# A change to a kernel

A Trainium2 kernel in raw Bass. Each change is traced through the code before it is run; then its result is given, and at the end why.

## The inputs

From the reference program:

~~~python
kernel_name = 'mk_xattn_ffn_d2_seqx_r4_952b55'
~~~

The reference program's inputs, by name, type and shape:

~~~text
x: float32 [8, 256, 256]
ctx_1024: float32 [8, 256, 256]
L0_ffn_w_gate: float32 [768, 256]
L0_ffn_w_up: float32 [768, 256]
L0_ffn_w_down: float32 [256, 768]
L1_xattn_Wq: float32 [256, 256]
L1_xattn_bq: float32 [256]
L1_xattn_Wk: float32 [256, 256]
L1_xattn_bk: float32 [256]
L1_xattn_Wv: float32 [256, 256]
L1_xattn_bv: float32 [256]
L1_xattn_Wo: float32 [256, 256]
L1_xattn_bo: float32 [256]
L1_ffn_W1: float32 [8, 256, 512]
L1_ffn_b1: float32 [8, 512]
L1_ffn_W2: float32 [8, 512, 256]
L1_ffn_b2: float32 [8, 256]
L1_ffn_Wr: float32 [256, 8]
L1_ffn_br: float32 [8]
~~~

## The kernel

This version passes the check below. Parts that the changes do not touch are left out, as marked.

~~~python
from contextlib import ExitStack
import concourse.bass as bass
from concourse import mybir
F32 = mybir.dt.float32
BF16 = mybir.dt.bfloat16
I32 = mybir.dt.int32
ALU = mybir.AluOpType
ACT = mybir.ActivationFunctionType
AX = mybir.AxisListType
RED = bass.bass_isa.ReduceOp
ds = bass.ds
P = 128
EPS = 1e-5
MASKED = -1e18
BIG = 1e18
class Count:
    def __init__(self, eng, sem):
        self.eng, self.sem, self.base, self.n = eng, sem, 0, 0
    def mark(self, ins):
        ins.then_inc(self.sem, 1)
        self.n += 1
        return self.base + self.n
    def wait(self):
        self.eng.wait_ge(self.sem, self.base + self.n)
    def enter(self, i, first, per):
        self.start = self.base + self.n
        self.base, self.n, self.per = self.start + (i - first) * per, 0, per
    def leave(self, times):
        assert self.n == self.per, self.n
        self.base, self.n = self.start + times * self.per, 0
class Steps:
    def __init__(self):
        self.base, self.n = 0, 0
# ... lines 34 to 40 left out
        self.base, self.n, self.per = self.start + i * per, 0, per
    def leave(self, times):
        assert self.n == self.per, self.n
        self.base, self.n = self.start + times * self.per, 0
def wait(eng, sem, value):
    if isinstance(value, int) and value <= 0:
        return
    eng.wait_ge(sem, value)
def build(nc, A, out):
    x, ctx_in = A["x"], A["ctx_1024"]
    B, S, D = x.shape
    T = B * S // P
    N = B * S
    H, HD = 16, D // 16
    KD = D // P
    F0 = A["L0_ffn_w_gate"].shape[0]
    KF = F0 // P
    QB = 32
# ... lines 59 to 64 left out
    with es:
        def sb(name, shape, dt=F32):
            return es.enter_context(nc.sbuf_tensor(name, shape, dt))
        def sem(name):
            return es.enter_context(nc.semaphore(name))
# ... lines 70 to 72 left out
        PS = es.enter_context(nc.psum_tensor("PS", [P, 8, 512], F32))
# ... lines 74 to 76 left out
        small = sb("small", [P, 5 * H * H])
# ... lines 78 to 99 left out
        w_in = sem("w_in")
        wa_in = sem("wa_in")
        dve_step = sem("dve_step")
        var_ready = sem("var_ready")
# ... lines 104 to 107 left out
        NS, NC = 4, 4
        ST = P * NC
        NJ = P // 8
        NBLK = NS * NJ
        NMAC = NBLK // 4
        NU = NS * 4
        ROWS = 6 * HD + 8 + H + 1
# ... lines 115 to 117 left out
        qst, kst = [[arena[:, (2 * o + par) * H * ST // 2:(2 * o + par + 1) * H * ST // 2].bitcast(BF16)
# ... lines 119 to 121 left out
        rawg = arena[:, a0:a0 + KD * F0].rearrange("p (f i) -> p f i", f=KF)
        rawu = arena[:, a0 + KD * F0:a0 + 2 * KD * F0].rearrange("p (f i) -> p f i", f=KF)
        rawd = arena[:, a0 + 2 * KD * F0:a0 + 3 * KD * F0].rearrange("p (o i) -> p o i", o=KD)
# ... lines 125 to 132 left out
        def split_words(words):
            return words.bitcast(BF16).rearrange("p (h a d) -> p h a d", h=H, a=6)
        part_buf = [split_words(wspace[:, 768 * k:768 * k + 768]) for k in range(4)]
        rest_buf = [wspace[:, 3072 + D * k:3072 + D * k + D].rearrange("p (h d) -> p h d", h=H) for k in range(4)]
        zq = [wspace[:, 4096 + D * k:4096 + D * k + D] for k in range(2)]
        sig = sb("sig", [P, 4, CH])
        work = sb("work", [P, 4 * KF * P])
        pt_more = sb("pt_more", [P, 4, S // P, S])
        prob = [sig[:, k, :] for k in range(4)]
# ... lines 142 to 147 stand in the diff
        val = [work[:, 2048 + 512 * k:2560 + 512 * k].rearrange("p (g v) -> p g v", v=QB) for k in range(2)]
        out_t = [pt_more[:].rearrange("p a b c -> p (a b c)"), zflat[:, 0:4 * ST]]
        sums = sb("sums", [P, 16])
        turned_out = small[:, 0:256].rearrange("p (i c d) -> p i c d", i=4, c=NC)
        mask_pat = sb("mask_pat", [P, 2, 8, H], BF16)
        comb = sb("comb", [P, QB], BF16)
        neg0 = sb("neg0", [P, 2, 16])
        nst0 = sb("nst0", [P, 2, 96], BF16)
        negt0 = sb("negt0", [96, 2, P], BF16)
        shift = sb("shift", [P, T])
        shift_ready = sem("shift_ready")
        pat_ready = sem("pat_ready")
        mask_ready = sem("mask_ready")
        ident_ready, select_ready = sem("ident_ready"), sem("select_ready")
        mask_in = sem("mask_in")
        zq_ready = sem("zq_ready")
        turn_done = sem("turn_done")
        h_ready, r_ready = sem("h_ready"), sem("r_ready")
        m_ready, l_ready = sem("m_ready"), sem("l_ready")
        m2_ready, k_ready, k_step = sem("m2_ready"), sem("k_ready"), sem("k_step")
        half0_ready, half1_ready = sem("half0_ready"), sem("half1_ready")
        a_scores, a_max, a_neg, a_turned, a_negt = (
            sem("a_scores"), sem("a_max"), sem("a_neg"), sem("a_turned"), sem("a_negt"))
# ... lines 171 to 182 left out
        FIRST_UNITS = 8
        MAIN_Q = [u for u in range(FIRST_UNITS, 8 * NS) if u % 2]
# ... lines 185 to 199 stand in the diff
        def wide(v, n):
            return v.unsqueeze(2).broadcast_to((P, H, n, HD))
        def half_bank(u, half):
            return 2 * (turn(u) % 4) + half if u < FIRST_UNITS else 6 + half
        def half_psum(u, half):
            return PS[0:6 * HD, half_bank(u, half), :].bitcast(BF16).rearrange("p (h n) -> p n h", h=8)
# ... lines 206 to 229 stand in the diff
                BANK7.append(("back", 4 * BACK_AT[i][0] + BACK_AT[i][1]))
        def before_on(bank, kind, k):
            n = bank.index((kind, k))
            return bank[n - 1] if n else (("half0", "half1")[bank is BANK7], FIRST_UNITS - 1)
# ... lines 234 to 262 left out
        HP = S // P
# ... lines 264 to 284 left out
        on = om[1].rearrange("p a b -> p (a b)")[:, 0:512].rearrange("p (h d) -> p h d", h=HP)
        oT = ok[0].rearrange("p a b -> p (a b)")[:, 0:512].rearrange("p (k n) -> p k n", k=KD)
        yo = ok[1].rearrange("p a b -> p (a b)")[:, 0:512].rearrange("p (h d) -> p h d", h=HP)
        select_row = sb("select_row", [96, H, P], BF16)
# ... lines 289 to 325 left out
        EARLY = T - 2 * HP
# ... lines 327 to 332 left out
        LAG = 4
# ... lines 334 to 348 left out
        def parts(w, name):
            first, n, step = (QPOS, KPOS)[w][name]
# ... lines 351 to 368 left out
        before = sb("before", [P, P])
# ... lines 370 to 379 left out
        first = sb("first", [P, T])
# ... lines 381 to 413 left out
        def turned_copy(copy, par, m, k):
            return copy(stackT[par][m // 4][:, 4 * (m % 4):4 * (m % 4) + 4, :].rearrange("p h n -> p (h n)"),
                        side[k][0:NP6, :].bitcast(BF16))
        @block.gpsimd
# ... lines 418 to 441 stand in the diff
                g.wait()
            g.mark(pool.affine_select(out=comb[:, HD:HD + 1], in_=comb[:, HD:HD + 1], compare_op=ALU.not_equal,
                                      fill=1.0, base=-(ROWS - 1), pattern=[[0, 1]], channel_multiplier=1))
            g.mark(pool.memset(magic[:], MAGIC))
            for k in range(2):
                g.mark(pool.affine_select(out=select_pat[:], in_=select_pat[:], compare_op=ALU.not_equal, fill=1.0,
                                          base=-32 * k, pattern=[[-1, H]], channel_multiplier=1))
                g.wait()
            pool.nop(nofuse=True).then_inc(pat_ready, 1)
            def query_mid(u):
                pool.wait_ge(r_ready, nth(u) + 1)
                pool.tensor_copy(part(u, "mid"), wide(rest_buf[slot(u)], 2)).then_inc(m2_ready, 1)
# ... lines 454 to 459 left out
            g.mark(pool.affine_select(out=before[:], in_=before[:], compare_op=ALU.is_ge, fill=0.0, base=-1,
                                      pattern=[[1, P]], channel_multiplier=-1))
# ... lines 462 to 471 left out
            def weight_chunk(k):
                if k == 0:
                    pool.wait_ge(scale_set, 1)
                chunk = raw[:, GC * k:GC * k + GC, :]
                each = [v[:, GC * k:GC * k + GC].unsqueeze(2).broadcast_to((P, GC, QB)) for v in (winv, wscale)]
                wq.mark(pool.tensor_tensor(chunk, chunk, each[0], ALU.mult))
                wq.wait()
                wq.mark(pool.tensor_scalar(chunk, chunk, MAGIC, 1.0, ALU.add, ALU.mult))
                wq.wait()
                wq.mark(pool.tensor_scalar(chunk, chunk, -MAGIC, 1.0, ALU.add, ALU.mult))
                wq.wait()
                pool.tensor_tensor(chunk, chunk, each[1], ALU.mult).then_inc(w_ready, 1)
            ks = Count(pool, k_step)
            def key_parts0(u):
# ... lines 486 to 492 stand in the diff
                ks.mark(pool.tensor_tensor(rest_, src, part(u, "high")[:, :, 0, :], ALU.subtract))
                ks.wait()
                ks.mark(pool.tensor_copy(part(u, "mid"), wide(rest_, 2)))
# ... lines 496 to 508 stand in the diff
                                          RED.absmax).then_inc(gall_ready, 1)
            all_max(0, 0)
            all_max(1, 1)
            def gate_int(cc, f, u):
                pool.wait_ge(gm_ready, u + 1)
                apart(pool)
                pool.tensor_scalar(gq[f], gq[f], -MAGIC, 1.0, ALU.add, ALU.mult).then_inc(gk_ready, 1)
            def sixteen(f, u):
# ... lines 517 to 519 left out
                pool.tensor_scalar(sg, sg, 65536.0, MAGIC, ALU.mult, ALU.add).then_inc(pool_step, 1)
                pool.wait_ge(pool_step, u + 1)
                apart(pool)
                pool.tensor_scalar(sg, sg, -MAGIC, 1.0, ALU.add, ALU.mult).then_inc(n_ready, 1)
# ... lines 524 to 550 left out
            steps = Steps(), Steps()
# ... lines 552 to 593 left out
        @block.sync
        def _(sp):
# ... lines 596 to 614 stand in the diff
                sp.dma_start(bqk[:, k, :], A["L1_xattn_" + name].partition_broadcast(P)).then_inc(b_in, 16)
            for k, name in enumerate(("bv", "bo")):
                sp.dma_start(bvo[:, k, :], A["L1_xattn_" + name].partition_broadcast(P)).then_inc(b_in, 16)
            sp.dma_start(Wr[:], A["L1_ffn_Wr"].rearrange("(k p) e -> p k e", p=P)).then_inc(b_in, 16)
            sp.dma_start(brB[:], A["L1_ffn_br"].partition_broadcast(P)).then_inc(b_in, 16)
            sp.wait_ge(zero_set, 1)
# ... lines 621 to 623 left out
            def load_ctx(b, par):
                if not (isinstance(b, int) and b < 2):
                    sp.wait_ge(pe7, ctx_turned(b - 2))
                sp.dma_start(ct[par], ctx_dram[:, ds(HP * b, HP), :]).then_inc(ct_in[par], 16)
            sp.wait_ge(x2_done, T)
# ... lines 629 to 632 left out
            sp.dma_start(W1, w1_dram).then_inc(e_in, 16)
            sp.dma_start(W2, w2_dram).then_inc(e_in, 16)
# ... lines 635 to 668 left out
        def _(act):
            def first_deviation(k, a, b):
                act.wait_ge(var_ready, k)
                act.activation(rstd[:, a:b], var[:, a:b], ACT.Sqrt).then_inc(sd_ready, 1)
            def z_of(u):
# ... lines 674 to 680 stand in the diff
                   .then_inc(zq_ready, 1)
# ... lines 682 to 688 stand in the diff
                    act.wait_ge(c_in[sn], 16)
                src = zq[k % 2] if o else C[:, NC * sn + k, :]
                act.copy(part(u, "high"), wide(src.rearrange("p (h d) -> p h d", h=H), 3)).then_inc(h_ready, 1)
            def mid0(u):
                act.wait_ge(r_ready, nth(u) + 1)
                act.copy(part(u, "mid"), wide(rest_buf[slot(u)], 2)).then_inc(m_ready, 1)
            def take_half0(u):
                sn = u // 8
                act.wait_ge(turn_done, 2 * turn(u) + 1)
                wait(act, a_second, NJ * (sn - 1))
                wait(act, v_done, 4 * (sn - 1))
                act.copy(half_stack(u, 0), half_psum(u, 0)).then_inc(half0_ready, 1)
            def exp(b):
                act.wait_ge(a_second, b + 1)
                wait(act, a_weighed, b - 3)
                act.activation(prob[b % 4], PS[:, 2 + b % 2, :], ACT.Exp, scale=float(HD) ** -0.5).then_inc(a_exp, 1)
            def take_values(m):
                act.wait_ge(v_done, m + 1)
                wait(act, a_weighed, 4 * (m - 1))
                act.copy(val[m % 2].rearrange("p g v -> p (g v)"), PS[:, 6, :]).then_inc(v_ready, 1)
            def take_out(m):
                act.wait_ge(a_weighed, 4 * m + 4)
                wait(act, back_done, 4 * (m // 4 - 1))
                act.copy(out_t[m // 4 % 2][:, ST * (m % 4):ST * (m % 4) + ST], PS[:, 4 + m % 2, :])\
                   .then_inc(out_ready, 1)
            def copy_weights(n):
                act.wait_ge(wt_done, n + 1)
                act.copy(weight_group(n), PS[:, 6, :]).then_inc(wt_copied, 1)
            for u in (0, 2, 4, 6):
                high0(u)
            first_deviation(1, 0, 4)
# ... lines 720 to 727 left out
            take_half0(0)
            z_of(5)
            high0(5)
# ... lines 731 to 759 stand in the diff
                act.copy(zT[:, :, h * 2 * P:(h + 1) * 2 * P],
# ... lines 761 to 809 left out
            product(0, 1)
# ... lines 811 to 817 stand in the diff
            def side_step(step, v, par):
                k = BANK[step]
                n = steps[k].next()
                if step == "turn z":
                    act.wait_ge(pe6, n)
                    act.copy(zTb, side[0].rearrange("p (k n) -> p k n", k=KD)).then_inc(ev6, 1)
                elif step == "turn ctx":
                    act.wait_ge(pe7, n)
                    act.copy(cTb, side[1].rearrange("p (k n) -> p k n", k=KD)).then_inc(ev7, 1)
                elif step == "turn out":
                    act.wait_ge(pe7, n)
                    act.copy(oT, side[1].rearrange("p (k n) -> p k n", k=KD)).then_inc(ev7, 1)
                elif step.startswith("rows"):
                    act.wait_ge(pe7, n)
                    act.copy(zr[int(step[5:]) % 2], side[1].rearrange("p (k n) -> p k n", k=KD)).then_inc(ev7, 1)
                elif step.startswith("parts") and k == 1:
                    act.wait_ge(pe7, n)
                    turned_copy(act.copy, par, int(step[6:]), 1).then_inc(ev7, 1)
            def high_parts(h):
                act.wait_ge(ev6, steps[0].now())
                act.wait_ge(ev7, steps[1].now())
                act.copy(parts(0, "high")[:, H * h:H * (h + 1)], qkf[:, 0, h].rearrange("p (j d) -> p j d", d=HD)
                         .unsqueeze(2).broadcast_to((P, H, 3, HD))).then_inc(high_ready, 1)
            def mid_parts(v):
                act.wait_ge(rest_ready, 2 * v + 1)
                act.copy(parts(0, "mid"), rest[:, 0:512].rearrange("p (j d) -> p j d", d=HD)
                         .unsqueeze(2).broadcast_to((P, HP * H, 2, HD))).then_inc(mid_ready, 1)
            def deviation(k, a=0, b=T):
                act.wait_ge(var_ready, k)
                act.activation(rstd[:, a:b], var[:, a:b], ACT.Sqrt).then_inc(sd_ready, 1)
            def exp(b, h):
# ... lines 849 to 851 left out
                act.activation(PT[h % NPT], st_bank[h % 2], ACT.Exp, scale=float(HD) ** -0.5).then_inc(e_done, 1)
            def take_half(b, half):
                act.wait_ge(pv_done, H * b + 8 * (half + 1))
                act.copy(OT[:, 2 * half:2 * half + 2, :].rearrange("p g n -> p (g n)"), PS[:, 4 + half, :])\
                   .then_inc(ot_ready, 1)
            def round_(v, par, before=True, after=True):
                for h in range(H):
                    b, _, hb = lagged(v, par, h, LAG)
                    if h == 4 and before:
                        take_half(v - 1, 1)
# ... lines 862 to 868 stand in the diff
                        high_parts(h - 3)
# ... lines 870 to 873 left out
            for step in FIRST:
                side_step(step, 0, 0)
                if step == "project 1":
                    for h in range(HP):
                        high_parts(h)
                    act.copy(parts(1, "high"), qkf[:, 1].rearrange("p h (j d) -> p (h j) d", d=HD).unsqueeze(2)
                             .broadcast_to((P, HP * H, 3, HD))).then_inc(k_high, 1)
                    mid_parts(0)
                    act.wait_ge(rest_ready, 2)
                    act.copy(parts(1, "mid"), rest[:, 512:1024].rearrange("p (j d) -> p j d", d=HD)
                             .unsqueeze(2).broadcast_to((P, HP * H, 2, HD))).then_inc(k_mid, 1)
            round_(0, 0, before=False)
            with act.Fori(0, B // 2 - 1) as i:
# ... lines 887 to 890 left out
                for k in range(2):
                    steps[k].leave(B // 2 - 1)
            round_(B - 1, 1, after=False)
            for h in range(H - LAG, H):
                exp(B - 1, h)
# ... lines 896 to 902 stand in the diff
                act.wait_ge(et_done, j + 1)
                wait(act, h_done, j - 1)
                act.copy(ezT[par], PS[:, par, 0:D].rearrange("p (k n) -> p k n", k=KD)).then_inc(et_copied, 1)
# ... lines 906 to 922 left out
        def _(dve):
            st = Count(dve, dve_step)
            def norm_stats(k, a=0, b=T):
                st.wait()
                mean_, tmp_, var_, rstd_ = mean[:, a:b], tmp[:, a:b], var[:, a:b], rstd[:, a:b]
                st.mark(dve.tensor_tensor(mean_, stats[:, a:b, 1], stats[:, a:b, 4], ALU.add))
                st.mark(dve.tensor_tensor(tmp_, stats[:, a:b, 1], stats[:, a:b, 4], ALU.subtract))
                st.mark(dve.tensor_tensor(var_, stats[:, a:b, 2], stats[:, a:b, 5], ALU.add))
                st.wait()
                st.mark(dve.tensor_tensor(tmp_, tmp_, tmp_, ALU.mult))
                st.mark(dve.tensor_scalar(mean_, mean_, 0.5, None, ALU.mult))
                st.mark(dve.tensor_scalar(var_, var_, 1.0 / D, EPS, ALU.mult, ALU.add))
                st.wait()
                dve.scalar_tensor_tensor(out=var_, in0=tmp_, scalar=0.25, in1=var_, op0=ALU.mult,
                                         op1=ALU.add).then_inc(var_ready, 1)
                dve.wait_ge(sd_ready, k)
                st.mark(dve.reciprocal(rstd_, rstd_))
                st.wait()
                st.mark(dve.tensor_tensor(tmp_, rstd_, rstd_, ALU.mult))
                st.wait()
                st.mark(dve.tensor_tensor(tmp_, tmp_, var_, ALU.mult))
                st.wait()
                st.mark(dve.tensor_scalar(tmp_, tmp_, -0.5, 1.5, ALU.mult, ALU.add))
                st.wait()
                st.mark(dve.tensor_tensor(rstd_, rstd_, tmp_, ALU.mult))
                st.wait()
# ... lines 949 to 962 left out
            st.mark(dve.transpose(ramp_t[:, 0:QB], ramp[:, 0:QB]))
            st.wait()
            st.mark(dve.tensor_tensor(ramp_t[:, QB:QB + 1], ramp_t[:, 0:1], ramp_t[:, QB:QB + 1], ALU.add))
            st.wait()
# ... lines 967 to 972 stand in the diff
                        first_bn(t)
                norm_stats(k, a, b)
                dve.scalar_tensor_tensor(out=shift[:, a:b], in0=mean[:, a:b], scalar=-1.0, in1=rstd[:, a:b],
                                         op0=ALU.mult, op1=ALU.mult).then_inc(shift_ready, 1)
            def first_bn(t):
                if t % 4 == 0:
                    dve.wait_ge(x_in[t // 4], 16)
                st.mark(dve.bn_stats(stats[:, t, :], X[:, t, :]))
            def rest_of(u):
                sn, k, o = split(u)
                dve.wait_ge(h_ready, nth(u) + 1)
                src = zq[k % 2] if o else C[:, NC * sn + k, :]
                dve.tensor_tensor(rest_buf[slot(u)], src.rearrange("p (h d) -> p h d", h=H), part(u, "high")[:, :, 0, :],
                                  ALU.subtract).then_inc(r_ready, 1)
            def low(u):
                if u % 2 == 0:
                    dve.wait_ge(m_ready, nth(u) + 1)
                else:
                    dve.wait_ge(m2_ready, u // 2 + 1)
                dve.wait_ge(r_ready, nth(u) + 1)
                dve.tensor_tensor(part(u, "low")[:, :, 0, :], rest_buf[slot(u)], part(u, "mid")[:, :, 0, :], ALU.subtract)\
                   .then_inc(l_ready, 1)
            def take_half1(u):
                sn = u // 8
                dve.wait_ge(turn_done, 2 * turn(u) + 2)
                wait(dve, a_second, NJ * (sn - 1))
                wait(dve, v_done, 4 * (sn - 1))
                dve.tensor_copy(half_stack(u, 1), half_psum(u, 1)).then_inc(half1_ready, 1)
# ... lines 1001 to 1014 left out
            def take_back(sn, qq):
                k = 4 * sn + qq
                dve.wait_ge(back_done, k + 1)
                o = PS[:, back_bank(sn, qq), :].rearrange("p (i c v) -> p i c v", i=4, c=NC)
                den_ = sums[:].rearrange("p (i c) -> p i c", i=4)
                st.mark(dve.reciprocal(den_, o[:, :, :, HD]))
                st.wait()
                dve.tensor_tensor(turned_out, o[:, :, :, 0:HD], den_.unsqueeze(3).broadcast_to((P, 4, NC, HD)), ALU.mult)                   .then_inc(back_ready, 1)
                dve.wait_ge(back_ready, k + 1)
                xq = X[:, NC * sn:NC * sn + NC, 64 * qq:64 * qq + 64].rearrange("p c (i d) -> p i c d", i=4)
                dve.tensor_tensor(xq, xq, turned_out, ALU.add).then_inc(x1_ready, 1)
            def bn(t):
                dve.wait_ge(x1_ready, 4 * (t // NC + 1))
# ... lines 1028 to 1036 left out
            low(6)
            take_half1(0)
            rest_of(3)
            low(1)
# ... lines 1041 to 1081 stand in the diff
                    st.wait()
# ... lines 1083 to 1092 stand in the diff
                bn(t)
            for qq in range(4):
# ... lines 1095 to 1101 stand in the diff
                    dve.wait_ge(z_ready, t + 1)
                    st.mark(dve.tensor_reduce(amax[:, 0, t // 4:t // 4 + 1], Zall[:, t - 3:t + 1, :], AX.XY, ALU.max,
                                              apply_absolute_value=True))
            st.wait()
            def quant_scale(k, slot, n, factor=None):
                dve.tensor_reduce(gmax[:, slot:slot + 1], amax[:, slot, 0:n], AX.X, ALU.max).then_inc(amax_ready, 1)
# ... lines 1108 to 1146 left out
            def up_step(cc, f, u, before=True):
                late = cc if f > 2 else cc - 1, (f - 3) % KF, u - 3
# ... lines 1149 to 1204 left out
            def product_int(i, par):
# ... lines 1206 to 1208 left out
                dve.tensor_scalar(ok[par], om[par], MAGIC, None, ALU.subtract).then_inc(ok_ready, 1)
            def residual(t, par):
                dve.wait_ge(down_done, t + 1)
                dve.scalar_tensor_tensor(out=x_tile(t), in0=PS[:, 6 + par, 0:D], scalar=qs[:, 8:9], in1=x_tile(t),
                                         op0=ALU.mult, op1=ALU.add).then_inc(x2_done, 1)
# ... lines 1214 to 1218 left out
            with dve.Fori(1, T // 2) as i:
# ... lines 1220 to 1222 left out
                product_int(i, 1)
                residual(2 * i, 0)
# ... lines 1225 to 1231 stand in the diff
            def zs(b):
                wait(dve, pe6, steps[0].now())
# ... lines 1234 to 1281 left out
            def rest_parts(v, w):
                dve.wait_ge(high_ready, HP * (v + 1)) if w == 0 else dve.wait_ge(k_high, v + 1)
                dve.tensor_tensor(both[:, 32 * w:32 * w + 32, :], qkf[:, w].rearrange("p h (j d) -> p (h j) d", d=HD),
                                  stack[:, w, :, 2, :], ALU.subtract).then_inc(rest_ready, 1)
            def low_parts(v, w):
                dve.wait_ge((mid_ready, k_mid)[w], v + 1)
                dve.wait_ge(rest_ready, 2 * v + 1 + w)
                dve.tensor_tensor(parts(w, "low")[:, :, 0, :], both[:, 32 * w:32 * w + 32, :],
                                  stack[:, w, :, 5, :], ALU.subtract).then_inc(low_ready, 1)
# ... lines 1291 to 1293 left out
            def max_parts(v, g):
# ... lines 1295 to 1299 left out
                dve.tensor_tensor(part[1], m, part[0], ALU.subtract).then_inc(neg_ready, 1)
            def route_row(t):
                normalise(t, Z[:, t, :]).then_inc(zr_ready, 1)
            def round_(v, par, before=True, after=True):
                for h in range(H):
                    row_max(v, h)
# ... lines 1306 to 1312 stand in the diff
                    if h % LAG == LAG - 1:
                        max_parts(v, g)
                    todo = planned(h, before, after)
                    first = len(todo) - 1 if h % LAG == LAG - 1 else len(todo)
                    first = max(first, 0)
# ... lines 1318 to 1337 left out
            with dve.Fori(0, B // 2 - 1) as i:
# ... lines 1339 to 1344 left out
                for k in range(2):
                    steps[k].leave(B // 2 - 1)
# ... lines 1347 to 1353 stand in the diff
                side_step(step, 0, 0)
            dve.wait_ge(ev6, steps[0].now())
# ... lines 1356 to 1366 left out
            dve.tensor_tensor(onehot, iota_e[:].unsqueeze(1).broadcast_to((P, T, E)),
                              first[:].unsqueeze(2).broadcast_to((P, T, E)), ALU.is_equal).then_inc(onehot_ready, 1)
# ... lines 1369 to 1478 left out
        def _(pe):
            def bank_free(bank, kind, k):
                kind, k = before_on(bank, kind, k)
                if kind == "half0":
                    pe.wait_ge(half0_ready, k + 1)
                elif kind == "half1":
                    pe.wait_ge(half1_ready, k + 1)
                elif kind == "values":
# ... lines 1487 to 1492 stand in the diff
                bank_free(BANK6, "weights", n)
                if n == 0:
# ... lines 1495 to 1500 left out
            def prepare(u):
                if u < FIRST_UNITS or u % 2:
                    pe.wait_ge(l_ready, nth(u) + 1)
                else:
# ... lines 1505 to 1511 stand in the diff
                    for h in range(8):
                        ins = pe.transpose(bank[:, P * h:P * h + P],
                                           part_buf[slot(u)][:, 8 * half + h].rearrange("p a d -> p (a d)"), identb[:])
                    ins.then_inc(turn_done, 1)
            def where(b):
                return b // NJ, b // NJ % 2, b % NJ
            def scores(b):
                sn, par, j = where(b)
                if j == 0:
# ... lines 1521 to 1539 stand in the diff
                        ins = pe.matmul(PS[:, 6, QB * (4 * k + c):QB * (4 * k + c) + QB], group(kst[par], c, j),
                                        comb[0:ROWS, :], start=True, stop=True)
                ins.then_inc(v_done, 1)
            def scores_less_max(b):
# ... lines 1544 to 1549 stand in the diff
                    dst = PS[:, 2 + b % 2, P * c:P * c + P]
                    pe.matmul(dst, group(kst[par], c, j), group(qst[par], c, j), start=True, stop=False)
                    ins = pe.matmul(dst, select_row[:, 4 * (b % 4) + c, :], negt0[:, m % 2, :], start=False, stop=True)
# ... lines 1553 to 1564 left out
            def turn_back(sn, qq):
                if sn < NS - 1:
                    bank_free(BANK7, "back", 4 * sn + qq)
                elif qq == 1:
                    pe.wait_ge(wt_copied, len(WEIGHTS_AT))
                else:
                    pe.wait_ge(back_ready, 4 * sn + (qq - 1 if qq else 0))
                pe.wait_ge(out_ready, 4 * (sn + 1))
                by_head = out_t[sn % 2].rearrange("p (n q) -> p q n", q=H)
                for k in range(4):
# ... lines 1575 to 1584 stand in the diff
                if 0 <= i - S2_LAG < NBLK:
                    scores_less_max(i - S2_LAG)
                if i % 4 == 0 and 4 <= i <= NBLK:
# ... lines 1588 to 1640 left out
            steps = Steps(), Steps()
# ... lines 1642 to 1742 left out
            def round_(v, par, loads, before=True, after=True):
                for h in range(H):
# ... lines 1745 to 1750 left out
                    first = 1 if h == LAG - 1 else len(todo)
# ... lines 1752 to 1859 left out
~~~

## The check

Each version is built for the chip and then run in the instruction-level simulator with its race detector on. The run must end, and the outputs must be finite and agree with the reference within bounds. A version can fail by a data race, a semaphore race, a deadlock, NaN or inf, wrong values, a read of memory that it has not written, or a refusal by the build. The simulator fills memory that was never written with NaN and refuses most reads of bytes that still belong to an earlier tile. The race detector takes semaphore waits and drains, with what follows from them, as order. Queue order serves between TensorE's matmuls and transposes, except in the row-tile case below; on another engine it does not order a compute instruction's write after an earlier compute instruction's read, whatever the distance. It also counts as data races, when nothing orders them, two engines on one PSUM bank and 32-partition quadrant, reads included; two matmuls from different row tiles of one tiling mode into one bank and quadrant; and two Pool instructions in which different Q7 cores both read or both write the same 16 partitions, the cores being counted from each operand's start partition. A wait on an engine's compute instruction covers its earlier compute instructions. Most reads of SBUF or PSUM bytes last written under another tensor's name are refused, padding included.

## Change 1, to the kernel above

~~~diff
--- before.py
+++ after.py
@@ -142,6 +142,10 @@
         for more in (sig[:].rearrange("p a b -> p (a b)"), pt_more[:].rearrange("p a b c -> p (a b c)")):
             part_buf += [split_words(more[:, 768 * k:768 * k + 768]) for k in range(2)]
             rest_buf += [more[:, 1536 + D * k:1536 + D * k + D].rearrange("p (h d) -> p h d", h=H) for k in range(2)]
+        for k in range(2):
+            at = 1024 * k
+            part_buf.append(split_words(work[:, at:at + 768]))
+            rest_buf.append(work[:, at + 768:at + 1024].rearrange("p (h d) -> p h d", h=H))
         ramp, ramp_t = work[:, 2048:2048 + P], work[:, 2048 + P:2048 + P + 33]
         select_pat = sb("select_pat", [96, H], BF16)
         mask_src = [work[P - QB:P, 1024 * o:1024 * o + 1024].bitcast(BF16) for o in range(2)]
@@ -185,15 +189,17 @@
         MAIN_K = [u for u in range(FIRST_UNITS, 8 * NS) if u % 2 == 0]
         QPOS = {"high": (0, 3, 2), "mid": (3, 2, 2), "low": (1, 1, 1)}
         KPOS = {"high": (1, 3, 1), "mid": (0, 2, 5), "low": (4, 1, 1)}
-        START = [0, 2, 4, 6, 1, 3, 5, 7]
+        ORDER = [0, 2, 4, 6, 1, 3, 5, 7]
         def turn(u):
-            return START.index(u) if u < FIRST_UNITS else u
+            return 8 * (u // 8) + ORDER.index(u % 8)
         def nth(u):
-            return START.index(u) if u < FIRST_UNITS else FIRST_UNITS + MAIN_Q.index(u)
+            return ORDER.index(u) if u < FIRST_UNITS else FIRST_UNITS + MAIN_Q.index(u)
         def slot(u):
-            return u if u < FIRST_UNITS else u % 4
+            if u < FIRST_UNITS or u % 2 == 0:
+                return u if u < FIRST_UNITS else u % 4
+            return (1, 3, 8, 9)[u // 2 % 4]
         def last_user(u):
-            return u - 8 if u < 12 else u - 4
+            return u - 8 if u < 12 or u % 2 else u - 4
         def part(u, name):
             first, n, step = (KPOS, QPOS)[u % 2][name]
             return part_buf[slot(u)][:, :, first:first + step * (n - 1) + 1:step, :]
@@ -206,24 +212,29 @@
         def half_stack(u, half):
             sn, k, o = split(u)
             return (kst, qst)[o][sn % 2][0:6 * HD, k, :].rearrange("p (n h) -> p n h", h=H)[:, :, 8 * half:8 * half + 8]
-        NEGB0 = PS[0:96, 1, 0:P // 2].bitcast(BF16)
+        NEGB0 = PS[0:96, 7, 0:P // 2].bitcast(BF16)
         def back_bank(sn, qq):
             return 7 if sn < NS - 1 else 7 - qq % 2
-        UNIT_AT = {NJ * (u // 8 - 1) + (5, 6, 7, 9, 10, 11, 13, 14)[u % 8]: u for u in range(FIRST_UNITS, 8 * NS)}
-        Z_AT = {i - 4: u for i, u in UNIT_AT.items() if u % 2}
-        H_AT = {i - 3: u for i, u in UNIT_AT.items() if u % 2}
-        L_AT = {i - 1: u for i, u in UNIT_AT.items() if u % 2}
+        def at(*steps):
+            order = [ORDER[k] for k in range(8)][8 - len(steps):]
+            return {NJ * (sn - 1) + i: 8 * sn + u for sn in range(1, NS) for i, u in zip(steps, order)}
+        UNIT_AT = at(5, 6, 8, 9, 10, 12, 13, 14)
+        Z_AT, H_AT = at(4, 5, 7, 8), at(5, 6, 8, 9)
+        R_AT, L_AT = at(6, 7, 9, 10), at(8, 9, 11, 12)
         BACK_AT = {NJ * (sn + 2) + qq: (sn, qq) for sn in range(NS - 1) for qq in range(4)}
         BN_AT = {NJ * (sn + 2) + 4 + k: NC * sn + k for sn in range(NS - 2) for k in range(NC)}
         WEIGHTS_AT = {i: n for n, i in enumerate([i for i in range(NJ * 3, NBLK + 1) if i % 4 != 3])}
-        NORM_AT, SCALE_AT = 8, 13
+        NORM_AT, SCALE_AT, SELECT_AT = 3, 18, 1
+        AMAX_AT = {7: 0, 11: 1, 15: 2, 17: 3}
         BANK6, BANK7 = [], []
         for i in range(NBLK + PV_LAG):
             if i % 4 == 3 and i < NBLK:
                 BANK6.append(("values", i // 4))
+            if i % 4 == 0 and 4 <= i <= NBLK:
+                BANK7.append(("max", i // 4 - 1))
             if i in UNIT_AT:
-                BANK6.append(("half0", UNIT_AT[i]))
-                BANK7.append(("half1", UNIT_AT[i]))
+                BANK6.append(("half0", turn(UNIT_AT[i])))
+                BANK7.append(("half1", turn(UNIT_AT[i])))
             if i in WEIGHTS_AT:
                 BANK6.append(("weights", WEIGHTS_AT[i]))
             if i in BACK_AT:
@@ -418,24 +429,8 @@
         def _(pool):
             g = Count(pool, pool_setup)
             g.mark(pool.memset(select_pat[:], 0.0))
-            g.mark(pool.memset(mask_pat[:, 0], 0.0))
-            g.mark(pool.memset(mask_pat[:, 1], 1.0))
             g.mark(pool.memset(comb[:], 0.0))
             g.wait()
-            M0 = 6 * HD
-            mq, mk = mask_pat[:, 0], mask_pat[:, 1]
-            g.mark(pool.affine_select(out=mq, in_=mq, compare_op=ALU.not_equal, fill=-BIG, base=-M0,
-                                      pattern=[[-1, 8], [0, H]], channel_multiplier=1))
-            g.mark(pool.affine_select(out=mk, in_=mk, compare_op=ALU.not_equal, fill=0.0, base=-M0,
-                                      pattern=[[-1, 8], [0, H]], channel_multiplier=1))
-            g.wait()
-            g.mark(pool.affine_select(out=mq, in_=mq, compare_op=ALU.not_equal, fill=-BIG, base=-M0 - 8,
-                                      pattern=[[0, 8], [-1, H]], channel_multiplier=1))
-            g.mark(pool.affine_select(out=mk, in_=mk, compare_op=ALU.is_ge, fill=0.0, base=M0 + 8 - 1,
-                                      pattern=[[0, 8], [1, H]], channel_multiplier=-1))
-            g.wait()
-            pool.affine_select(out=mk, in_=mk, compare_op=ALU.is_ge, fill=1.0, base=M0 + 8 + H - 1,
-                               pattern=[[0, 8], [0, H]], channel_multiplier=-1).then_inc(pat_ready, 1)
             for k in (0, 1, 4):
                 g.mark(pool.affine_select(out=comb[:, 0:HD], in_=comb[:, 0:HD], compare_op=ALU.not_equal, fill=1.0,
                                           base=-HD * k, pattern=[[-1, HD]], channel_multiplier=1))
@@ -486,7 +481,7 @@
                 sn, k, _ = split(u)
                 if k == 0:
                     pool.wait_ge(c_in[sn], 16)
-                pool.wait_ge(turn_done, 2 * last_user(u) + 2)
+                pool.wait_ge(turn_done, 2 * turn(last_user(u)) + 2)
                 src, rest_ = C[:, NC * sn + k, :].rearrange("p (h d) -> p h d", h=H), rest_buf[slot(u)]
                 ks.mark(pool.tensor_copy(part(u, "high"), wide(src, 3)))
                 ks.wait()
@@ -496,13 +491,16 @@
                 ks.wait()
                 pool.tensor_tensor(part(u, "low")[:, :, 0, :], rest_, part(u, "mid")[:, :, 0, :], ALU.subtract)\
                     .then_inc(k_ready, 1)
-            for u in range(FIRST_UNITS, 8 * NS):
-                if u % 2 == 0:
-                    key_parts0(u)
-                else:
-                    query_mid(u)
-                    if u // 2 >= 8:
-                        weight_chunk(u // 2 - 8)
+            for sn in range(1, NS):
+                for u in ORDER:
+                    if u % 2 == 0:
+                        key_parts0(8 * sn + u)
+                    else:
+                        query_mid(8 * sn + u)
+                        if sn > 1 and u < 7:
+                            weight_chunk(3 * (sn - 2) + u // 2)
+            weight_chunk(6)
+            weight_chunk(7)
             def all_max(k, slot):
                 pool.wait_ge(amax_ready, k + 1)
                 pool.partition_all_reduce(gall[:, slot:slot + 1], gmax[:, slot:slot + 1], P,
@@ -596,19 +594,21 @@
             def load_quarter(q):
                 sp.dma_start(C[:, 4 * q:4 * q + 4, :], ctx_dram[:, 4 * q:4 * q + 4, :]).then_inc(c_in[q], 16)
                 sp.dma_start(X[:, 4 * q:4 * q + 4, :], x_dram[:, 4 * q:4 * q + 4, :]).then_inc(x_in[q], 16)
-            load_quarter(0)
-            load_quarter(1)
-            sp.dma_start(rawg, A["L0_ffn_w_gate"].rearrange("(f p) i -> p f i", p=P)).then_inc(w_in, 16)
-            sp.dma_start(rawu, A["L0_ffn_w_up"].rearrange("(f p) i -> p f i", p=P)).then_inc(w_in, 16)
-            sp.dma_start(rawd, A["L0_ffn_w_down"].rearrange("(o p) i -> p o i", p=P)).then_inc(w_in, 16)
-            load_quarter(2)
-            load_quarter(3)
-            sp.wait_ge(mask_ready, 2)
-            for par in range(2):
+            def load_masks(par):
                 for o in range(2):
                     sp.dma_start((qst, kst)[o][par][6 * HD:ROWS],
                                  mask_src[o][0:ROWS - 6 * HD].unsqueeze(1).broadcast_to((ROWS - 6 * HD, NC, H * P)))\
                       .then_inc(mask_in, 16)
+            load_quarter(0)
+            load_quarter(1)
+            sp.wait_ge(mask_ready, 2)
+            load_masks(0)
+            load_quarter(2)
+            load_quarter(3)
+            load_masks(1)
+            sp.dma_start(rawg, A["L0_ffn_w_gate"].rearrange("(f p) i -> p f i", p=P)).then_inc(w_in, 16)
+            sp.dma_start(rawu, A["L0_ffn_w_up"].rearrange("(f p) i -> p f i", p=P)).then_inc(w_in, 16)
+            sp.dma_start(rawd, A["L0_ffn_w_down"].rearrange("(o p) i -> p o i", p=P)).then_inc(w_in, 16)
             for k, name in enumerate(("Wq", "Wk", "Wv", "Wo")):
                 sp.dma_start(rawa[:, k], A["L1_xattn_" + name].rearrange("(o p) i -> p o i", p=P)).then_inc(wa_in, 16)
             for k, name in enumerate(("bq", "bk")):
@@ -674,7 +674,7 @@
                 sn, k, _ = split(u)
                 t = NC * sn + k
                 if k == 0:
-                    act.wait_ge(shift_ready, min(sn + 1, 3))
+                    act.wait_ge(shift_ready, min(sn + 1, 2))
                 if u >= 4:
                     act.wait_ge(r_ready, nth(u - 4) + 1)
                 act.activation(zq[k % 2], X[:, t, :], ACT.Identity, bias=shift[:, t:t + 1], scale=rstd[:, t:t + 1])\
@@ -682,7 +682,9 @@
             def high0(u):
                 sn, k, o = split(u)
                 if u >= FIRST_UNITS:
-                    act.wait_ge(turn_done, 2 * last_user(u) + 2)
+                    act.wait_ge(turn_done, 2 * turn(last_user(u)) + 2)
+                    if slot(u) >= 8:
+                        act.wait_ge(mask_in, 16 * 4)
                 if o:
                     act.wait_ge(zq_ready, u // 2 + 1)
                 elif k == 0:
@@ -731,29 +733,26 @@
             take_half0(2)
             z_of(7)
             high0(7)
-            for u in (4, 6, 1):
-                take_half0(u)
-            first_deviation(2, 4, 8)
-            for u in (3, 5, 7):
+            for u in (4, 6, 1, 3, 5, 7):
                 take_half0(u)
             for i in range(NBLK + PV_LAG + 2):
+                if i - 1 in UNIT_AT:
+                    take_half0(UNIT_AT[i - 1])
+                if i % 4 == 0 and 4 <= i <= NBLK:
+                    take_values(i // 4 - 1)
+                if i - 1 in WEIGHTS_AT:
+                    copy_weights(WEIGHTS_AT[i - 1])
                 if 0 <= i - S2_LAG < NBLK:
                     exp(i - S2_LAG)
-                if i % 4 == 3 and i < NBLK:
-                    take_values(i // 4)
-                if i in UNIT_AT:
-                    take_half0(UNIT_AT[i])
                 if i % 4 == 3 and i >= 11:
                     take_out(i // 4 - 2)
+                if i == NORM_AT:
+                    first_deviation(2, 4, T)
                 if i in Z_AT:
                     z_of(Z_AT[i])
                 if i in H_AT:
                     high0(H_AT[i])
-                if i == NORM_AT:
-                    first_deviation(3, 8, T)
-                if i in WEIGHTS_AT:
-                    copy_weights(WEIGHTS_AT[i])
-            act.wait_ge(var_ready, 4)
+            act.wait_ge(var_ready, 3)
             act.activation(rstd[:], var[:], ACT.Sqrt).then_inc(sd_ready, 1)
             for h in range(T // 2):
                 act.wait_ge(zt_done, h + 1)
@@ -811,7 +810,7 @@
             with act.Fori(1, T // 2) as i:
                 product(i, 0)
                 product(i, 1)
-            act.wait_ge(var_ready, 5)
+            act.wait_ge(var_ready, 4)
             act.activation(rstd[:], var[:], ACT.Sqrt).then_inc(sd_ready, 1)
             steps = Steps(), Steps()
             pe_side, ev_side = (pe6, pe7), (ev6, ev7)
@@ -862,7 +861,7 @@
                     if h >= LAG or before:
                         exp(b, hb)
                     if not after and h == 2:
-                        deviation(6, 0, EARLY)
+                        deviation(5, 0, EARLY)
                     for step in planned(h, before, after):
                         side_step(step, v + 1, 1 - par)
                     if after and h in (3, 4):
@@ -896,7 +895,7 @@
             take_half(B - 1, 1)
             for step in FINISH:
                 side_step(step, B + 1, 1)
-            deviation(7, EARLY, T)
+            deviation(6, EARLY, T)
             for step in LATE:
                 side_step(step, 0, 0)
             def rows(j, par):
@@ -967,6 +966,24 @@
             st.mark(dve.tensor_scalar(ident[:], ramp, ramp_t[:, QB:QB + 1], None, ALU.is_equal))
             st.wait()
             dve.tensor_copy(identb[:], ident[:]).then_inc(ident_ready, 1)
+            M0 = 6 * HD
+            edge = slice(P - QB, P)
+            row = ramp_t[edge, QB:QB + 1]
+            def along(first, n, axis):
+                return ramp[edge, first:first + n].unsqueeze(axis).broadcast_to((QB, 8, H))
+            same, late = small[edge, 0:P].rearrange("p (t h) -> p t h", t=8), ramp_t[edge, 0:1]
+            st.mark(dve.tensor_scalar(same, along(M0, 8, 2), row, None, ALU.is_equal))
+            st.mark(dve.tensor_scalar(late, row, float(ROWS - 1), None, ALU.is_ge))
+            st.wait()
+            st.mark(dve.scalar_tensor_tensor(out=mask_pat[edge, 0], in0=along(M0 + 8, H, 1), scalar=row, in1=same,
+                                             op0=ALU.is_equal, op1=ALU.add))
+            st.mark(dve.scalar_tensor_tensor(out=mask_pat[edge, 1], in0=along(M0 + 7, H, 1), scalar=row, in1=same,
+                                             op0=ALU.is_ge, op1=ALU.subtract))
+            st.wait()
+            for o in range(2):
+                dve.tensor_scalar(mask_src[o].rearrange("p (r n) -> p r n", r=H), mask_pat[edge, o]
+                                  .rearrange("p t h -> p (t h)").unsqueeze(1).broadcast_to((QB, H, P)),
+                                  late if o else -BIG, None, ALU.add if o else ALU.mult).then_inc(mask_ready, 1)
             def first_norm(k, a, b, counted=True):
                 for t in range(a, b):
                     if counted:
@@ -1041,41 +1058,42 @@
             take_half1(2)
             rest_of(5)
             low(3)
-            dve.wait_ge(pat_ready, 2)
-            for o in range(2):
-                dve.tensor_copy(mask_src[o].rearrange("p (r n) -> p r n", r=H), mask_pat[P - QB:P, o]
-                                .rearrange("p t h -> p (t h)").unsqueeze(1).broadcast_to((QB, H, P)))\
-                   .then_inc(mask_ready, 1)
-            dve.tensor_copy(select_row[:], select_pat[:].unsqueeze(2).broadcast_to((96, H, P))).then_inc(select_ready, 1)
             take_half1(4)
             rest_of(7)
             low(5)
             take_half1(6)
             low(7)
-            take_half1(1)
-            first_norm(2, 4, 8)
-            for u in (3, 5, 7):
+            for u in (1, 3, 5, 7):
                 take_half1(u)
             WQ = NQ // 4
-            for i in range(NBLK + 4):
+            for i in range(NBLK + 5):
+                if i - 1 in UNIT_AT:
+                    take_half1(UNIT_AT[i - 1])
                 if i < NBLK:
                     row_max0(i)
-                if i in UNIT_AT:
-                    take_half1(UNIT_AT[i])
                 if i % 4 == 3 and i < NBLK:
                     max_parts0(i // 4)
                 if i % 4 == 0 and i >= 4 and i <= NBLK:
                     take_turned(i // 4 - 1)
-                if i in H_AT:
-                    rest_of(H_AT[i])
-                if i < 8:
-                    first_bn(8 + i)
+                if i - 1 in BACK_AT:
+                    take_back(*BACK_AT[i - 1])
+                if i in R_AT:
+                    rest_of(R_AT[i])
+                if i in L_AT:
+                    low(L_AT[i])
+                if i < 3:
+                    for t in range(4 * i + 4, 4 * i + 8):
+                        first_bn(t)
+                if i == SELECT_AT:
+                    dve.wait_ge(pat_ready, 1)
+                    dve.tensor_copy(select_row[:], select_pat[:].unsqueeze(2).broadcast_to((96, H, P)))\
+                       .then_inc(select_ready, 1)
                 if i == NORM_AT:
-                    first_norm(3, 8, T, counted=False)
-                if SCALE_AT - 4 <= i < SCALE_AT:
-                    if i == SCALE_AT - 4:
+                    first_norm(2, 4, T, counted=False)
+                if i in AMAX_AT:
+                    if AMAX_AT[i] == 0:
                         dve.wait_ge(w_in, 48)
-                    q = i - (SCALE_AT - 4)
+                    q = AMAX_AT[i]
                     st.mark(dve.tensor_reduce(wscale[:, WQ * q:WQ * q + WQ], raw[:, WQ * q:WQ * q + WQ, :], AX.X, ALU.max,
                                               apply_absolute_value=True))
                 if i == SCALE_AT:
@@ -1083,10 +1101,6 @@
                     st.mark(dve.tensor_scalar(wscale, wscale, 1.0 / 7.0, 1e-12, ALU.mult, ALU.max))
                     st.wait()
                     dve.reciprocal(winv, wscale).then_inc(scale_set, 1)
-                if i in L_AT:
-                    low(L_AT[i])
-                if i in BACK_AT:
-                    take_back(*BACK_AT[i])
                 if i in BN_AT:
                     bn(BN_AT[i])
             for t in range(2 * NC, 3 * NC):
@@ -1095,7 +1109,7 @@
                 take_back(NS - 1, qq)
             for t in range(3 * NC, T):
                 bn(t)
-            norm_stats(4)
+            norm_stats(3)
             for t in range(T):
                 normalise(t, Zall[:, t, :]).then_inc(z_ready, 1)
                 if t % 4 == 3:
@@ -1225,7 +1239,7 @@
                 st.leave(T // 2 - 1)
             residual(T - 1, 1)
             dve.memset(nst[:], 0.0).then_inc(init_ready, 1)
-            norm_stats(5)
+            norm_stats(4)
             dve.wait_ge(b_in, 96)
             steps = Steps(), Steps()
             pe_side, ev_side = (pe6, pe7), (ev6, ev7)
@@ -1306,7 +1320,7 @@
                     if after and h == 0:
                         zs(v + 1)
                     if not after and h == 2:
-                        norm_stats(6, 0, EARLY)
+                        norm_stats(5, 0, EARLY)
                     if not after and 2 < h < EARLY + 3:
                         route_row(h - 3)
                     g = h // LAG
@@ -1347,7 +1361,7 @@
             round_(B - 1, 1, after=False)
             for step in FINISH:
                 side_step(step, B + 1, 1)
-            norm_stats(7, EARLY, T)
+            norm_stats(6, EARLY, T)
             for t in range(EARLY, T):
                 route_row(t)
             for step in LATE:
@@ -1487,6 +1501,8 @@
                     pe.wait_ge(v_ready, k + 1)
                 elif kind == "weights":
                     pe.wait_ge(wt_copied, k + 1)
+                elif kind == "max":
+                    pe.wait_ge(a_negt, k + 1)
                 else:
                     pe.wait_ge(back_ready, k + 1)
             def turn_weights(n):
@@ -1505,7 +1521,7 @@
                     pe.wait_ge(k_ready, MAIN_K.index(u) + 1)
                 for half in range(2):
                     if u >= FIRST_UNITS:
-                        bank_free((BANK6, BANK7)[half], f"half{half}", u)
+                        bank_free((BANK6, BANK7)[half], f"half{half}", turn(u))
                     elif turn(u) >= 4:
                         pe.wait_ge((half0_ready, half1_ready)[half], turn(u) - 3)
                     bank = PS[0:6 * HD, half_bank(u, half), :].bitcast(BF16)
@@ -1521,19 +1537,22 @@
                     pe.wait_ge(half0_ready, 8 * (sn + 1))
                     pe.wait_ge(half1_ready, 8 * (sn + 1))
                 if b == 0:
+                    pe.wait_ge(mask_in, 16 * 2)
+                if b == NJ:
                     pe.wait_ge(mask_in, 16 * 4)
                 wait(pe, a_max, b - 1)
-                if b % 4 == 1:
-                    wait(pe, a_negt, b // 4)
                 for c in range(NC):
                     ins = pe.matmul(PS[:, b % 2, P * c:P * c + P], group(qst[par], c, j), group(kst[par], c, j),
                                     start=True, stop=True)
                 ins.then_inc(a_scores, 1)
             def turn_max(m):
+                bank_free(BANK7, "max", m)
                 pe.wait_ge(a_neg, m + 1)
                 pe.transpose(NEGB0, nst0[:, m % 2, :], identb[:]).then_inc(a_turned, 1)
             def values0(m):
                 bank_free(BANK6, "values", m)
+                if m == 0:
+                    pe.wait_ge(pat_ready, 1)
                 for k in range(4):
                     sn, par, j = where(4 * m + k)
                     for c in range(NC):
@@ -1544,6 +1563,8 @@
                 sn, par, j = where(b)
                 m = b // 4
                 wait(pe, a_exp, b - 1)
+                if b == 0:
+                    pe.wait_ge(select_ready, 1)
                 if b % 4 == 0:
                     pe.wait_ge(a_negt, m + 1)
                 for c in range(NC):
@@ -1575,10 +1596,9 @@
                     ins = pe.transpose(PS[:, back_bank(sn, qq), P * k:P * k + P], by_head[:, 4 * qq + k], ident[:])
                 ins.then_inc(back_done, 1)
             pe.wait_ge(ident_ready, 1)
-            for u in START:
+            for u in ORDER:
                 prepare(u)
             pe.wait_ge(init_ready, 1)
-            pe.wait_ge(select_ready, 1)
             for i in range(NBLK + PV_LAG):
                 if i < NBLK:
                     scores(i)
~~~

### Trace

1. The diff, hunk by hunk.
- Buffers: slots 8 and 9 of `part_buf`/`rest_buf` are added in `work[:, 0:2048]`, which `mask_src` shares on partitions 96-127.
- Order: `ORDER`, `turn`, `nth`, `slot` and `last_user` change.
- Banks: `NEGB0` moves from PSUM bank 1 to bank 7. Some of the `*_AT` tables change and `("max", m)` enters `BANK7`.
- Pool: the mask patterns go, `pat_ready` now counts to 1, and unit and weight-chunk order changes.
- SP: `load_masks(0)` and `load_masks(1)` are split around two quarters, and weights load after them.
- Scalar: waits for `shift_ready`, `mask_in` and `turn_done` change, as do the order within a step and the `var_ready` numbers.
- Vector: masks are built from `ramp`, norms are merged, and the main loop is reordered. `take_back` and `take_half1` come one step later.
- TensorE: `bank_free` gains "max", a wait on `pat_ready` is added, and waits on `mask_in` and `select_ready` move.

2. Do the new masks hold the old values? `M0 = 96` and `ROWS = 121`. If `ramp` holds the column and `row` the partition, as `ident` needs, plane 0 is (104+h == p) + (96+t == p), times -BIG. This matches both removed selects. Plane 1 is (103+h >= p) - same + (p >= 120). Rows 96-103 give 1-same, rows 104-119 give 1 for h > p-104, and row 120 gives 1, all as before. Shapes are (32, 8, 16), and all operands start at partition 96. `late` overwrites `ramp_t[edge, 0:1]` after an `st.wait()`. The lines that fill `ramp` are left out.

3. Can slots 8 and 9 overwrite mask sources? Their first users are units 13 and 15. `high0` has `if slot(u) >= 8: act.wait_ge(mask_in, 16 * 4)`, a count that needs all four DMAs. `rest_of` and `query_mid` follow through `h_ready` and `r_ready`. Closed. `val[0]` overwrites `ramp` only after `v_done`, which follows scores, `mask_in` and `mask_ready`.

4. Slot reuse. Odd units 9, 11, 13, 15, 17 get slots 1, 3, 8, 9, 1. `last_user(17) = 9` and `last_user(9) = 1`, both correct. Even units 8, 10, 12, 14 get 0, 2, 0, 2 with last users 0, 2, 8, 10. Waits use `2 * turn(last_user(u)) + 2`, and `turn(8) = 8`, `turn(10) = 9`, so both halves are covered.

5. Schedule of section 1. Units 8, 10, 12, 14, 9, 11, 13, 15 sit at i = 5, 6, 8, 9, 10, 12, 13, 14. For unit 9, z is at 4, high at 5, rest at 6, low at 8 and turn at 10. `z_of(13)` at 7 waits for rest of unit 9, issued at 6. Weight chunks are 0-2, 3-5, 6, 7, so eight in all. `norm_stats` numbers 2 to 6 match the Scalar waits.

6. Is `mask_in` sound? SP issues two increments of 16 in `load_masks(0)`, then quarters, then two more in `load_masks(1)`, with no wait between the pairs. TensorE does `if b == 0: pe.wait_ge(mask_in, 16 * 2)`. The Trainium skill's DMA page says that completion is not FIFO per issuing engine and that DMAs in flight on one semaphore can fill each other's count. The count 32 can therefore be met partly by par 1's DMAs. That is a possible semaphore race. It stays open, and its occurrence depends on timing or on how the detector treats one queue.

7. Bank 7 order. `BANK7` takes "max" at i = 4, 8, ..., 64, before the half or back of the same i. On TensorE, `scores(i)` and `scores_less_max` precede the `if i % 4 == 0 and 4 <= i <= NBLK` branch. Its body is left out, but the list gives it `turn_max(i // 4 - 1)`. In section 1, max 1 at i=8 follows half1 of the unit at 6. The Vector engine takes that at its step 7, before `take_turned(1)` at 8. At i=12 the predecessor is the half at 10, taken at 11. These trips close.

8. Do the "back" entries close as well? `BACK_AT` has keys 32, 33, 34, 35 for sn=0 with qq 0 to 3. The list there runs max 7, back 0, back 1, back 2, back 3, then at i=36 max 8. So `before_on(BANK7, "max", 8)` returns ("back", 3). `bank_free` then executes `pe.wait_ge(back_ready, 4)` ahead of the transpose that increments `a_turned`.

9. Who raises `back_ready` to 4? Vector step 33 runs `take_back(0, 0)`, step 34 `take_back(0, 1)` and step 35 `take_back(0, 2)`, which makes 3. Step 36 runs in this order: `row_max0(36)`, then `take_turned(i // 4 - 1)` = `take_turned(8)`, then `if i - 1 in BACK_AT: take_back(*BACK_AT[i - 1])` = `take_back(0, 3)`. The body of `take_turned` is left out. It consumes `NEGB0` of max 8, whose only completion signal is `.then_inc(a_turned, 1)` in `turn_max(8)`, so it needs the ninth increment. The Vector queue is in order, so `take_back(0, 3)` stands behind that wait.

10. Can anything break the ring? `row_max0(36)` is served, since `scores(36)` is issued before `turn_max(8)` and waits only for `a_max` 35. After that TensorE waits for `back_ready >= 4` from the Vector engine. The Vector engine waits for `a_turned >= 9` from TensorE. No other instruction increments either semaphore. Timing does not matter, so every schedule stops here. The same ring would recur at i=52 with ("back", 7).

11. Other places. `turn_back(3, 0)` on bank 7 waits for `out_ready` 16, which follows `a_negt` 16, so its read of `NEGB0` is done. `range(NBLK + 5)` reaches i=68 for back (2, 3). `select_ready` is given at Vector step 1 and `pat_ready` is raised before it by Pool.

12. Two faults remain. The partial count on `mask_in` is met earlier in time, but it needs an unfavourable completion order or a detector that treats one queue's DMAs as unordered. The ring between `turn_max(8)` and `take_back(0, 3)` is certain on every schedule. The forecast is that the run stops in a deadlock near step 36, with a semaphore race as the next likeliest report.

Verdict before the run: it deadlocks (chance of passing: 4 in 100).

### Result

The version failed with a semaphore race.

~~~text
SemaphoreRace: PE (I-4972) waits for semaphore $119 mask_in >= 32, which can be met by SP (I-727) (incremented it to 16), SP (I-728) (incremented it to 32) and also by SP (I-733) (incremented it to 48), SP (I-734) (incremented it to 64): on hardware the wait may pass after either.
~~~

## Trying a fix

Step 6 found the reported race: PE's `mask_in >= 32` can pass on I-733 and I-734 instead of I-727 and I-728. SP must order the second pair after 32. Steps 8 to 10 found a separate ring; `take_back` must precede `take_turned`.

~~~diff
--- before.py
+++ after.py
@@ -606,4 +606,5 @@
             load_quarter(2)
             load_quarter(3)
+            sp.wait_ge(mask_in, 16 * 2)
             load_masks(1)
             sp.dma_start(rawg, A["L0_ffn_w_gate"].rearrange("(f p) i -> p f i", p=P)).then_inc(w_in, 16)
@@ -1074,8 +1075,8 @@
                 if i % 4 == 3 and i < NBLK:
                     max_parts0(i // 4)
+                if i - 1 in BACK_AT:
+                    take_back(*BACK_AT[i - 1])
                 if i % 4 == 0 and i >= 4 and i <= NBLK:
                     take_turned(i // 4 - 1)
-                if i - 1 in BACK_AT:
-                    take_back(*BACK_AT[i - 1])
                 if i in R_AT:
                     rest_of(R_AT[i])
~~~

The SP wait puts the last two mask increments after the two that TensorE counts, and it depends only on DMAs already issued. At Vector steps 36 and 52 the back copy now raises `back_ready` to 4 and 8 before the wait for the turned maximum, while its own transpose was issued one step earlier. The remaining risk is a third fault in the left-out lines or in the reordered buffers, which the early stop hid. Chance of passing: 77 in 100.

The patched version passed the check.

The run confirms that the SP wait removes the race; it was not run on a chip. The wait cures it, but gives up overlap between the mask pairs. "SP must order" is too strong: a semaphore per pair would also do. The `take_back` move was not tested alone, and the ring rests on left-out lines of `take_turned`. No other printed place needs mending.

## Why change 1 failed

The rule that decides is the one step 6 took from the Trainium skill's DMA page. For a wait for at least a count, an uncounted increment is safe when it is ordered after the wait, or after the increments that the wait counted. Before the change TensorE waited only for 64, the total of all four.

The second rule is for in-order queues: an engine has to raise what another engine needs before it waits for that engine's reply.

A chip is exposed too. The rows number 121 - 96 = 25. If the instruction carries that dimension, the page's rule gives k = 5, and 11 counts are posted at once per DMA. Four issued DMAs then give 44, above 32, with no data landed. Whether TensorE would arrive that early is not run.

The trace in hindsight. Step 6 found the race and quoted the right wait, then left it open by calling it dependent on timing "or on how the detector treats one queue". Step 12 went wrong by ranking it below the ring because it needed "an unfavourable completion order". The detector reports that other increments can meet a wait, with no bad order needed. The printed `16 * 2` against four unseparated increments of 16 was enough. Step 12 itself noted that this wait is met earlier: it stands at `b == 0`, far ahead of step 36.

The ring of steps 8 to 10 was not run, because the report came first. By the printed order it looks real: `turn_max(8)` needs `back_ready` 4, while `take_turned(8)` precedes `take_back(0, 3)`. The patched version moves `take_back(*BACK_AT[i - 1])` ahead of `take_turned` and passes. That agrees with steps 8 to 10 but does not prove them, since no run had the SP wait without the move.

To carry over. When a wait for the total of several DMAs on one semaphore is split into a partial count, check whether each later DMA's increment on that semaphore is ordered after the wait, or after the increments that the wait counts. If it is ordered after neither, the partial wait is a semaphore race for the checker, with no bad completion order needed, and it ranks ahead of a deadlock that is reached later.
